# A change to a kernel

A Trainium2 kernel in raw Bass. Each change is traced through the code before it is run; then its result is given, and at the end why.

## The inputs

From the reference program:

~~~python
kernel_name = 'mk_hybrid_d1_jaxref_r8_1fccc2'
~~~

The reference program's inputs, by name, type and shape:

~~~text
L0_attn_a_x: float32 [8, 512, 128]
L0_attn_a_W_qkv: float32 [128, 3072]
L0_attn_a_RF: float32 [16, 64, 64]
L0_attn_a_W_out: float32 [1024, 128]
L0_attn_a_b_out: float32 [128]
L0_attn_b_w_qkvb: float32 [3088, 128]
L0_attn_b_w_o: float32 [128, 1024]
L0_attn_b_ln_g: float32 [128]
L0_attn_b_ln_b: float32 [128]
L0_ffn_Wr: float32 [128, 8]
L0_ffn_W1: float32 [8, 128, 512]
L0_ffn_W2: float32 [8, 512, 128]
~~~

## The kernel

This version passes the check below. Parts that the changes do not touch are left out, as marked.

~~~python
from contextlib import ExitStack
import concourse.bass as bass
from concourse import mybir
F32 = mybir.dt.float32
U32 = mybir.dt.uint32
ALU = mybir.AluOpType
ACT = mybir.ActivationFunctionType
AX_X = mybir.AxisListType.X
P = 128
BATCH, SEQ, DIM = 8, 512, 128
NT = SEQ // P
HEADS, DH = 16, 64
# ... lines 13 to 28 left out
T = BATCH
# ... lines 30 to 32 left out
NTAU = P // BL
# ... lines 34 to 93 left out
        self.before = K.sb(ctx, f"{tag}_before", [P, NT, EXPERTS])
# ... lines 95 to 311 left out
def load_and_fold_weights(K, C, A, inp):
    nc = K.nc
    with ExitStack() as ctx:
# ... lines 315 to 341 left out
        def read_banks(eng, copy, which, limit=None, later=False):
# ... lines 343 to 392 left out
        def _(pool):
# ... lines 394 to 406 left out
            for j in range(4):
                pool.wait_ge(ident_step, 5 + j)
                by_head = A["of_head"][:, :, :].rearrange("p a (e r) -> p a e r", e=2)
                pool.affine_select(out=by_head, in_=by_head, compare_op=ALU.not_equal, fill=1.0, base=-32 * j,
# ... lines 411 to 491 left out
def linear_attention(K, C, A, rows, parts):
    nc = K.nc
    x = C["x"]
    with ExitStack() as ctx:
# ... lines 496 to 806 left out
        def _(dve):
# ... lines 808 to 817 left out
            def scale(t, par, half):
# ... lines 819 to 823 left out
            def body(t, par):
# ... lines 825 to 848 left out
                scale(t, par, 0)
                scale(t, par, 1)
# ... lines 851 to 892 left out
class ExpertLayer:
# ... lines 894 to 966 left out
        e = dve.value_load(self.C["table"][0:1, 1, j:j + 1], min_val=0, max_val=EXPERTS - 1)
        if b >= W1_SLOTS:
            dve.wait_ge(self.F["hid_done"], b - W1_SLOTS + 1)
        dve.tensor_copy(self.w1_now[:, b % W1_SLOTS, :], self.C["w1"][:, bass.ds(e, 1), :].rearrange("p a f -> p (a f)"))\
            .then_inc(self.F["w1_ready"], 1)
    def weigh(self, eng, j):
        b, u = self.slot(j)
        eng.wait_ge(self.F["y_done"], b + 1)
        eng.activation(self.y[:, u, :], self.y_bank[j % 2][:, 0:P], ACT.Copy, scale=self.blk[:, u, DIM:DIM + 1])\
            .then_inc(self.F["y_ready"], 1)
class FinalSum:
    SLOTS = 4
    def __init__(self, K, C, part, parts, out):
        self.x, self.part, self.parts, self.out = C["x"], part, parts, out
        self.part_in = [K.sem(f"part_in{i}") for i in range(self.SLOTS)]
        self.sum_step, self.x_stored = K.sem("sum_step"), K.sem("x_stored")
    def x_of(self, t):
        return self.x[:, t * NT:(t + 1) * NT, :]
    def load(self, sp):
        for t in range(BATCH):
            if t >= self.SLOTS:
                sp.wait_ge(self.sum_step, 2 * (t - self.SLOTS) + 2)
            for k in range(2):
                sp.dma_start(self.part[:, t % self.SLOTS, k, :, :],
                             self.parts.rearrange("(k t g p) c -> k t p g c", k=2, t=BATCH, p=P)[k, t])\
                    .then_inc(self.part_in[t % self.SLOTS], 16)
    def store(self, act):
        for t in range(BATCH):
            act.wait_ge(self.sum_step, 2 * t + 2)
            act.dma_start(self.out[t].rearrange("(g p) c -> p g c", p=P), self.x_of(t)).then_inc(self.x_stored, 16)
        act.wait_ge(self.x_stored, 16 * BATCH)
    def add(self, dve):
        for t in range(BATCH):
            dve.wait_ge(self.part_in[t % self.SLOTS], 32 * (t // self.SLOTS + 1))
            for k in range(2):
                if k:
                    dve.wait_ge(self.sum_step, 2 * t + 1)
                dve.tensor_tensor(self.x_of(t), self.x_of(t), self.part[:, t % self.SLOTS, k, :, :], ALU.add)\
                    .then_inc(self.sum_step, 1)
def delta_memory(K, C, cd, gd, inp, rows, parts, out):
    nc = K.nc
    x = C["x"]
    QH = HEADS // 4
    with ExitStack() as ctx:
        h = K.sb(ctx, "b_h", [P, 2, T, DIM])
        hT = K.sb(ctx, "b_hT", [P, 2, TOK])
        exps = K.sb(ctx, "b_exp", [P, EXPS, 512])
        kq = K.sb(ctx, "b_kq", [P, 2, 2, TOK])
        gram = C["wide"][:, :].rearrange("p (a b k h) -> p a b k h", a=NTAU, b=32, k=2)
        outT = K.sb(ctx, "b_outT", [P, 2, T, 2, DH])
        res = outT[:, 0, :, :, :].rearrange("p t j c -> p t (j c)")
        v = K.sb(ctx, "b_v", [P, NTAU, HD])
        part = v[:, :, :].rearrange("p (g k) c -> p g k c", k=2)
        coef = K.sb(ctx, "b_coef", [P, T, T, 2, HEADS])
        sums = K.sb(ctx, "b_sums", [P, 2, T, 2, HEADS])
        rsum = K.sb(ctx, "b_rsum", [P, T, 2, HEADS])
        den = K.sb(ctx, "b_den", [P, T, 2, HEADS])
        rden = K.sb(ctx, "b_rden", [P, T, 2, HEADS])
        beta = K.sb(ctx, "b_beta", [P, T, HEADS])
        gamma = K.sb(ctx, "b_gamma", [P, T, HEADS])
        key_scale = K.sb(ctx, "b_key_scale", [P, T, HEADS])
        out_scale = K.sb(ctx, "b_out_scale", [P, T, HEADS])
        prod = K.sb(ctx, "b_prod", [P, T, T, HEADS])
        mix = K.sb(ctx, "b_mix", [P, T, T, HEADS])
        mix_tok = K.sb(ctx, "b_mix_tok", [P, NTAU, T, HEADS])
        spread = K.sb(ctx, "b_spread", [P, 2, QH, NTAU, T, T])
        own = K.sb(ctx, "b_own", [P, T])
        own_wide = K.sb(ctx, "b_own_wide", [P, 2, T])
        sums_raw = prod[:, 0:4, :, :].rearrange("p a t h -> p (a t h)").rearrange("p (a t b) -> p a t b", a=2, t=T)
        ln = LayerNorm(K, ctx, "b_ln", T)
        ln_out = LayerNorm(K, ctx, "b_ln_out", T)
        ring = [K.pb(ctx, f"b_ring{i}") for i in range(4)]
        g_bank = [K.pb(ctx, f"b_g{i}") for i in range(2)]
        s_bank = K.pb(ctx, "b_s")
        r_bank = K.pb(ctx, "b_r")
        names = ["h_ready", "hT_full", "hT_ready", "v_full", "v_ready", "kq_full", "exp_ready", "kq_ready",
                 "gram_done", "gram_read0", "gram_read1", "sums_read", "beta_logit", "beta_exp", "solve_step",
                 "gram_stored", "coef_loaded", "mix_ready", "mix_stored", "tok_loaded", "own_step", "bias_set", "spread_built",
                 "mixed_full", "outT_ready", "att_done", "att_read", "normed", "scaled", "x_ready", "parts_added"]
        S = {n: K.sem(f"b_{n}") for n in names}
        part_in = [K.sem(f"b_part_in{g}") for g in range(NG)]
        def x_tile(g, t):
            return x[:, g + t * NG, :]
        def x_group(g):
            return x[:, 0:BATCH * NT, :].rearrange("p (t g) c -> p g t c", g=NG)[:, g, :, :]
        def routed_ids(m, j):
            return C["part_ids"][:, :, :].rearrange("p (t g) k -> p g t k", g=NG)[:, m, 4 * j:4 * j + 4, :]
        def quarter(tokens, j):
            return tokens.rearrange("c (e a f n) -> c e f a n", e=2, f=2, n=BL // 2 * T)[:, j % 2, j // 2, :, :]
        kq_flat = kq[:, :, :, :].rearrange("p a b n -> p (a b n)")
        v_flat = v[:, :, :].rearrange("p a c -> p (a c)")
        F = ExpertLayer.FLOATS
        homes, o = {}, 0
        for name in ("hidT", "blkT", "y"):
            homes[name] = v_flat[:, o:o + F[name]]
            o += F[name]
        SENT = NT * 2 * ROW
        late_sents = [v_flat[:, o + i * SENT:o + (i + 1) * SENT].rearrange("p (n k c) -> p n k c", n=NT, k=2) for i in range(2)]
        homes["w1_now"] = kq_flat[:, 0:F["w1_now"]]
        homes["blk"] = hT[:, :, :].rearrange("p a n -> p (a n)")[:, 0:F["blk"]]
        late_res = kq_flat[:, F["w1_now"]:F["w1_now"] + T * DIM].rearrange("p (t c) -> p t c", t=T)
        router = Router(K, C, ctx, "g_route", r_bank, None, None, rows, late_sents)
        ffn = ExpertLayer(K, C, ctx, "g", 1, rows, parts, homes, (s_bank, g_bank[0]), ring[0:2], ring[2:4])
        block_table = BlockTable(K, C, "g", rows, exps[:, :, :].rearrange("p a n -> p (a n)"),
                                 ((0, B_FULL[0]), B_FULL, (B_FULL[1], BLOCKS)))
        final = FinalSum(K, C, spread[:, :, :, :, :, :].rearrange("p i h a t b -> p (i h a t b)")
                         .rearrange("p (i k g c) -> p i k g c", i=FinalSum.SLOTS, k=2, g=NT), parts, out)
        def route(r):
            m, j = r // 2, r % 2
            router.use(*((r % 2, r // 2) if r < 6 else (r - 4, 0)))
            router.tiles = lambda _: [x_tile(m, 4 * j + n) for n in range(NT)]
            router.ids = lambda _: routed_ids(m, j)
            return r
        def routes_of_mixing(m):
            return (2 * m - 2, 2 * m - 1) if m in (1, 2) else None
        def res_of(m):
            return late_res if m == 2 else res
        def value_bank(k):
            return ring[k % 4 if k < 8 else (k + 2) % 4]
        block = ctx.enter_context(nc.Block())
        def scale_and_add(eng, m, i):
            if i == 0:
                eng.wait_ge(S["normed"], m + 1)
                eng.tensor_tensor(res_of(m), res_of(m), C["ln_g"][:, :].unsqueeze(1).to_broadcast([P, T, DIM]), ALU.mult)\
                    .then_inc(S["scaled"], 1)
            elif i == 1:
                eng.wait_ge(S["scaled"], 2 * m + 1)
                eng.tensor_tensor(res_of(m), res_of(m), C["ln_b"][:, :].unsqueeze(1).to_broadcast([P, T, DIM]), ALU.add)\
                    .then_inc(S["scaled"], 1)
            else:
                eng.wait_ge(S["scaled"], 2 * m + 2)
                eng.tensor_tensor(x_group(m), x_group(m), res_of(m), ALU.add).then_inc(S["x_ready"], 1)
        @block.sync
        def _(sp):
            def store_products(g):
                sp.wait_ge(S["gram_read0"], (g + 1) * PAIRS)
                wait_apart(sp, S["gram_read1"], (g + 1) * PAIRS, K.passed)
                if g > 0:
                    sp.wait_ge(S["coef_loaded"], g * 16)
                for b in range(BL):
                    sp.dma_start(gd.rearrange("(j a b) s n -> j b s a n", j=2, b=T)[b // T, b % T],
                                 gram[b * T:(b + 1) * T, :, (b % 4) * T:(b % 4 + 1) * T, :, :]
                                 .rearrange("p a t k h -> p a (t k h)")).then_inc(S["gram_stored"], 16)
            def load_coef(g):
                wait_apart(sp, S["gram_stored"], (g + 1) * 16 * BL, K.passed)
                if g > 0:
                    sp.wait_ge(S["mix_ready"], g)
                sp.dma_start(coef[:, :, :, :, :].rearrange("p s t k h -> p (s t k h)"), gd.rearrange("b s n -> b (s n)"))\
                    .then_inc(S["coef_loaded"], 16)
            def store_mix(m):
                sp.wait_ge(S["mix_ready"], m + 1)
                if m > 0:
                    wait_apart(sp, S["tok_loaded"], m * 32, K.passed)
                sp.dma_start(cd.rearrange("b s n -> b (s n)"), mix[:, :, :, :].rearrange("p s t h -> p (s t h)"))\
                    .then_inc(S["mix_stored"], 16)
            def load_mix(m):
                wait_apart(sp, S["mix_stored"], (m + 1) * 16, K.passed)
                if m > 0:
                    sp.wait_ge(S["spread_built"], 4 * m)
                for j in range(2):
                    sp.dma_start(mix_tok[j * DH:(j + 1) * DH, :, :, :].rearrange("p a t h -> p a (t h)"),
                                 cd.rearrange("(j a b) s n -> j (b s) a n", j=2, b=T)[j]).then_inc(S["tok_loaded"], 16)
            for g in range(NG):
                for k in range(2):
                    sp.dma_start(part[:, g, k, :].rearrange("p (t c) -> p t c", t=T),
                                 parts.rearrange("(k t g p) c -> k g p t c", k=2, t=T, p=P)[k, g]).then_inc(part_in[g], 16)
            store_products(0)
            load_coef(0)
            for g in range(1, NG):
                store_mix(g - 1)
                load_mix(g - 1)
                store_products(g)
                load_coef(g)
            load_experts(sp, C, inp, C["w_in"][1])
            store_mix(NG - 1)
            load_mix(NG - 1)
            block_table.store_unused(sp)
            wait_apart(sp, block_table.table_ready, 1, K.passed)
            wait_apart(sp, S["v_ready"], 16 * NG, K.passed)
            router.sent_all(sp, (2, 2))
            for j in range(BLOCKS):
                if j == B_FULL[0]:
                    wait_apart(sp, block_table.table_ready, 2, K.passed)
                    router.sent_all(sp, (3, 3))
                elif j == B_FULL[1] - 3:
                    block_table.store_tails(sp)
                elif j == B_FULL[1]:
                    block_table.tails_stored(sp)
                    wait_apart(sp, block_table.table_ready, 3, K.passed)
                    router.sent_all(sp, (3, 3, 1, 1))
                ffn.fetch(sp, j)
            ffn.stored(sp)
            final.load(sp)
        @block.gpsimd
        def _(pool):
            def own_block():
                pool.memset(own_wide[:, :, :], 1.0).then_inc(S["own_step"], 1)
                pool.wait_ge(S["own_step"], 1)
                pool.affine_select(out=own_wide[:, :, :], in_=own_wide[:, :, :], compare_op=ALU.is_gt, fill=0.0, base=1,
                                   pattern=[[-DH, 2], [-T, T]], channel_multiplier=1).then_inc(S["own_step"], 1)
                pool.wait_ge(S["own_step"], 2)
                pool.affine_select(out=own_wide[:, :, :], in_=own_wide[:, :, :], compare_op=ALU.is_gt, fill=0.0, base=T,
                                   pattern=[[DH, 2], [T, T]], channel_multiplier=-1).then_inc(S["own_step"], 1)
                pool.wait_ge(S["own_step"], 3)
                pool.tensor_tensor(own[:, :], own_wide[:, 0, :], own_wide[:, 1, :], ALU.add).then_inc(S["own_step"], 1)
                pool.wait_ge(S["own_step"], 4)
            def root(r):
                router.root(pool, route(r))
            def send(r):
                router.send(pool, route(r))
            ln.root(pool, C["minus_half"], 0)
            own_block()
            ln.root(pool, C["minus_half"], 1)
            ln.root(pool, C["minus_half"], 2)
            ln.root(pool, C["minus_half"], 3)
            ln_out.root(pool, C["minus_half"], 0)
            root(0)
            root(1)
            send(0)
            ln_out.root(pool, C["minus_half"], 1)
            send(1)
            root(2)
            root(3)
            send(2)
            send(3)
            ln_out.root(pool, C["minus_half"], 2)
            root(4)
            root(5)
            ln_out.root(pool, C["minus_half"], 3)
            for j in range(BLOCKS):
                ffn.scatter(pool, j)
                if j == 6:
                    root(6)
                elif j == 9:
                    root(7)
# ... lines 1202 to 1205 left out
        def _(pe):
# ... lines 1207 to 1226 left out
                    elif k >= 4:
                        pe.wait_ge(S["v_ready"], 16 * m + k - 3)
                    pe.matmul(value_bank(k)[:, :], hT[:, m % 2, (k // 2) * P:(k // 2 + 1) * P],
                              C["b_vT"][:, (k % 2) * 512:(k % 2) * 512 + 512], start=True, stop=True)\
                        .then_inc(S["v_full"], 1)
                    if m == 2 and k == 4:
                        routing(routes_of_mixing(1)[1], 2)
                if m == NG - 1:
                    routing(routes_of_mixing(2)[1], 2)
            def routing(r, step):
                if step == 0:
                    router.turn(pe, route(r))
                elif step == 1:
                    router.score(pe, route(r))
                else:
                    router.rank(pe, route(r))
            def keys_and_queries(g):
                pe.wait_ge(S["hT_ready"], 2 * g + 2)
                if g > 0:
                    pe.wait_ge(S["v_ready"], 16 * g)
                    pe.wait_ge(S["sums_read"], g)
                for j in range(4):
                    pe.matmul(s_bank[32 * j:32 * j + 32, 256:512], C["b_betaT"][:, :], quarter(hT[:, g % 2, :], j),
                              start=True, stop=True)
                def project(p):
                    for k in range(4):
                        n = 4 * p + k
                        if n >= 4:
                            pe.wait_ge(S["kq_ready"], 32 * g + n - 3)
                        kind, half = k // 2, k % 2
                        w = C["b_qkT"][:, (1 - kind) * HD + p * P:(1 - kind) * HD + (p + 1) * P]
                        pe.matmul(ring[n % 4][:, :], w, hT[:, g % 2, half * 512:half * 512 + 512], start=True, stop=True)\
                            .then_inc(S["kq_full"], 1)
                def products(p):
                    pe.wait_ge(S["kq_ready"], 32 * g + 4 * p + 4)
                    for kind in range(2):
                        for j in range(4):
                            pe.matmul(s_bank[32 * j:32 * j + 32, 0:256], C["head_ind"][:, kind, p, :],
                                      quarter(kq[:, p % 2, kind, :], j), start=(p == 0 and kind == 0),
                                      stop=(p == PAIRS - 1 and kind == 1), skip_group_check=True)
                    if p >= 1:
                        pe.wait_ge(S["gram_read0"], PAIRS * g + p)
                        pe.wait_ge(S["gram_read1"], PAIRS * g + p)
                    elif g >= 2:
                        pe.wait_ge(S["att_read"], g - 1)
                    wait_apart(pe, S["kq_ready"], 32 * g + 4 * p + 4, K.passed)
                    for a in range(NTAU):
                        for j in range(4):
                            c = (4 * a + j) * 32
                            for hh in range(2):
                                r = slice(hh * DH, (hh + 1) * DH)
                                ins = pe.matmul(g_bank[hh][32 * j:32 * j + 32, a * 64:(a + 1) * 64],
                                                kq[r, p % 2, 0, c:c + 32], kq[r, p % 2, :, c:c + 32], start=True, stop=True)
                    ins.then_inc(S["gram_done"], 1)
                project(0)
                for p in range(PAIRS):
                    if p + 1 < PAIRS:
                        project(p + 1)
                    products(p)
            def mix_values(m):
                grams = min(m + 2, NG)
                pe.wait_ge(S["kq_ready"], 32 * grams)
                pe.wait_ge(S["v_ready"], 16 * (m + 1))
                def project_out(p):
                    if p == 0:
                        pe.wait_ge(S["gram_read0"], PAIRS * grams)
                        pe.wait_ge(S["gram_read1"], PAIRS * grams)
                        if m == NG - 1:
                            pe.wait_ge(S["att_read"], m)
                    pe.wait_ge(S["outT_ready"], 16 * m + 2 * p + 2)
                    for t in range(T):
                        ins = pe.matmul(g_bank[t // 4][:, (t % 4) * P:(t % 4 + 1) * P], outT[:, p % 2, t, :, :],
                                        C["b_oT"][:, p, :], start=(p == 0 and t % 4 == 0),
                                        stop=(p == PAIRS - 1 and t % 4 == 3), skip_group_check=True)
                    ins.then_inc(S["att_done"], 1)
                for p in range(PAIRS):
                    if p % 2 == 0:
                        pe.wait_ge(S["spread_built"], 4 * m + p // 2 + 1)
                    if p >= 2:
                        pe.wait_ge(S["outT_ready"], 16 * m + 2 * p - 2)
                    for a in range(NTAU):
                        for j in range(2):
                            r = slice(j * DH, (j + 1) * DH)
                            for hh in range(2):
                                hd = (2 * p + hh) * DH
                                ins = pe.matmul(ring[(2 * p + j) % 4][hh * DH:(hh + 1) * DH, :]
                                                .rearrange("c (t a b) -> c t a b", t=T, a=NTAU)[:, :, a, :],
                                                v[r, a, hd:hd + DH], spread[r, p // 2 % 2, (2 * p + hh) % QH, a, :, :],
                                                start=True, stop=True)
                            if a == NTAU - 1:
                                ins.then_inc(S["mixed_full"], 1)
                    if p >= 1:
                        project_out(p - 1)
                    if routes_of_mixing(m):
                        first, second = routes_of_mixing(m)
                        if p in (0, 1, 3):
                            routing(first, (0, 1, 3).index(p))
                        elif p in (5, 6):
                            routing(second, p - 5)
                project_out(PAIRS - 1)
            turn(0)
            keys_and_queries(0)
            for m in range(NG):
                values(m)
                if m + 1 < NG:
                    keys_and_queries(m + 1)
                mix_values(m)
            pe.wait_ge(S["sums_read"], NG)
            ffn.turn(pe, 0)
            ffn.weights_loaded(pe)
            ffn.hidden(pe, 0)
            pe.wait_ge(S["att_read"], NG)
            ffn.turn(pe, 1)
            for j in range(BLOCKS):
                if j + 2 < BLOCKS:
                    ffn.turn(pe, j + 2)
                if j + 1 < BLOCKS:
                    ffn.hidden(pe, j + 1)
                ffn.output(pe, j)
                for r, at in ((4, (0, 1, 4)), (5, (7, 8, 11)), (6, (13, 14, 18)), (7, (21, 22, 25))):
                    if j in at:
                        routing(r, at.index(j))
        @block.scalar
        def _(act):
            def turned(g):
                for q in range(2):
                    act.wait_ge(S["hT_full"], 2 * g + q + 1)
                    act.copy(hT[0:DIM - 1, g % 2, :].rearrange("c (b t) -> c t b", t=T)[:, 4 * q:4 * q + 4, :],
                             ring[q][0:DIM - 1, :].rearrange("c (t b) -> c t b", t=4)).then_inc(S["hT_ready"], 1)
            def values(m):
                if m == 0:
                    act.wait_ge(S["parts_added"], 2 * NG)
                for k in range(16):
                    if k == 8 and m + 1 < NG:
                        turned(m + 1)
                    act.wait_ge(S["v_full"], 16 * m + k + 1)
                    act.copy(v[:, k // 2, (k % 2) * 512:(k % 2) * 512 + 512], value_bank(k)[:, :]).then_inc(S["v_ready"], 1)
                    if m == 2 and k == 3:
                        routing(routes_of_mixing(1)[1], 1)
                if m == NG - 1:
                    routing(routes_of_mixing(2)[1], 1)
            def routing(r, step):
                if step == 0:
                    router.turned(act, route(r))
                elif step == 1:
                    router.exponent(act, route(r))
            def keys_and_queries(g):
                def gram_copy(p):
                    act.wait_ge(S["gram_done"], g * PAIRS + p + 1)
                    if p == 0 and g > 0:
                        act.wait_ge(S["gram_stored"], g * 16 * BL)
                    act.copy(gram[:, :, :, :, 2 * p].rearrange("p a b k -> p a k b"),
                             g_bank[0][:, :].rearrange("p (a k b) -> p a k b", a=NTAU, k=2)).then_inc(S["gram_read0"], 1)
                    act.copy(gram[:, :, :, :, 2 * p + 1].rearrange("p a b k -> p a k b"),
                             g_bank[1][:, :].rearrange("p (a k b) -> p a k b", a=NTAU, k=2)).then_inc(S["gram_read1"], 1)
                for n in range(32):
                    act.wait_ge(S["kq_full"], g * 32 + n + 1)
                    if n >= EXPS:
                        act.wait_ge(S["kq_ready"], g * 32 + n + 1 - EXPS)
                    act.activation(exps[:, n % EXPS, :], ring[n % 4][:, :], ACT.Exp, bias=-1.0).then_inc(S["exp_ready"], 1)
                    if n % 4 == 3 and n >= 4:
                        gram_copy(n // 4 - 1)
# ... lines 1389 to 1394 stand in the diff
                    act.wait_ge(S["mixed_full"], 16 * m + n + 1)
                    if j == 0 and p >= 2:
                        act.wait_ge(S["att_done"], PAIRS * m + p - 1)
# ... lines 1398 to 1409 stand in the diff
            for m in range(NG):
                values(m)
                if m + 1 < NG:
                    keys_and_queries(m + 1)
                mix_values(m)
            ffn.turned(act, 0)
            ffn.turned(act, 1)
            ffn.relu(act, 0)
            for j in range(BLOCKS):
                if j + 2 < BLOCKS:
                    ffn.turned(act, j + 2)
                if j + 1 < BLOCKS:
                    ffn.relu(act, j + 1)
                ffn.weigh(act, j)
                for r, at in ((4, (0, 3)), (5, (7, 10)), (6, (13, 17)), (7, (21, 24))):
                    if j in at:
                        routing(r, at.index(j))
            final.store(act)
        @block.vector
        def _(dve):
            steps = [0]
            def then(ins):
                steps[0] += 1
                ins.then_inc(S["solve_step"], 1)
                dve.wait_ge(S["solve_step"], steps[0])
            def h_tiles(g):
                return [h[:, g % 2, t, :] for t in range(T)]
            def statistics(g):
                ln.statistics(dve, [x_tile(g, t) for t in range(T)], g)
            def normalize(g):
                if g >= 2:
                    dve.wait_ge(S["hT_full"], 2 * (g - 1))
                ln.apply(dve, [x_tile(g, t) for t in range(T)], h_tiles(g), g).then_inc(S["h_ready"], 1)
            def unit_sums():
                then(dve.reciprocal(rsum[:, :, :, :], sums[:, 0, :, :, :]))
            def unit_sums_of_rows(m):
                dve.wait_ge(S["coef_loaded"], (m + 1) * 16)
                by_row = coef[:, :, :, :, :].rearrange("p s t k h -> p s (t k) h")
                then(dve.tensor_tensor(by_row, by_row, rsum[:, :, 0, :].unsqueeze(2).to_broadcast([P, T, 2 * T, HEADS]),
                                       ALU.mult))
            def denominators():
                then(dve.tensor_copy(den[:, :, :, :], coef[:, 0, :, :, :]))
                for s in range(1, T - 1):
                    then(dve.tensor_tensor(den[:, s + 1:T, :, :], den[:, s + 1:T, :, :], coef[:, s, s + 1:T, :, :], ALU.add))
                diag = coef[:, :, :, 1, :].rearrange("p s t h -> p (s t) h")[:, T + 1::T + 1, :]
                then(dve.tensor_tensor(den[:, 1:T, 1, :], den[:, 1:T, 1, :], diag, ALU.add))
                then(dve.tensor_tensor(den[:, :, :, :], den[:, :, :, :], rsum[:, :, :, :], ALU.mult))
                then(dve.memset(den[:, 0, 0, :], 1.0))
            def reciprocals():
                then(dve.tensor_scalar(rden[:, :, :, :], den[:, :, :, :], EPS, None, ALU.add))
                then(dve.reciprocal(rden[:, :, :, :], rden[:, :, :, :]))
            def factors(m):
                dve.wait_ge(S["beta_exp"], m + 1)
                then(dve.tensor_scalar(beta[:, :, :], beta[:, :, :], 1.0, None, ALU.add))
                then(dve.reciprocal(beta[:, :, :], beta[:, :, :]))
                then(dve.tensor_tensor(gamma[:, :, :], beta[:, :, :], den[:, :, 0, :], ALU.mult))
                then(dve.tensor_tensor(gamma[:, :, :], gamma[:, :, :], rden[:, :, 0, :], ALU.mult))
                dve.scalar_tensor_tensor(out=out_scale[:, :, :], in0=rden[:, :, 1, :], scalar=SCALE, in1=rsum[:, :, 1, :],
                                         op0=ALU.mult, op1=ALU.mult)
                then(dve.scalar_tensor_tensor(out=key_scale[:, :, :], in0=rden[:, :, 0, :], scalar=-1.0, in1=rsum[:, :, 0, :],
                                              op0=ALU.mult, op1=ALU.mult))
            def scale_keys():
                then(dve.tensor_tensor(coef[:, :, :, 0, :], coef[:, :, :, 0, :], key_scale[:, :, :].unsqueeze(1)
                                       .to_broadcast([P, T, T, HEADS]), ALU.mult))
            def substitute(m, r):
                n = T - r
                if r == T - 1 and m > 0:
                    dve.wait_ge(S["mix_stored"], m * 16)
                then(dve.tensor_tensor(mix[:, r, r:T, :], coef[:, r, r:T, 1, :],
                                       gamma[:, r, :].unsqueeze(1).to_broadcast([P, n, HEADS]), ALU.mult))
                if r == 0:
                    return
                then(dve.tensor_tensor(prod[:, 0:r, r:T, :],
# ... lines 1483 to 1485 left out
            def scale_out():
                dve.tensor_tensor(mix[:, :, :, :], mix[:, :, :, :], out_scale[:, :, :].unsqueeze(1)
                                  .to_broadcast([P, T, T, HEADS]), ALU.mult).then_inc(S["mix_ready"], 1)
            def build(m, q):
                n = 4 * m + q
                if n == 0:
                    dve.wait_ge(S["own_step"], 4)
                dve.wait_ge(S["tok_loaded"], 32 * (m + 1))
                if n >= 2:
                    dve.wait_ge(S["mixed_full"], 4 * (n - 1))
                by_head = mix_tok[:, :, :, :].rearrange("p a t h -> p h (a t)")[:, q * QH:(q + 1) * QH, :]
                dve.tensor_tensor(spread[:, q % 2, :, :, :, :].rearrange("p h a t b -> p h (a t) b"),
                                   by_head.unsqueeze(3).to_broadcast([P, QH, NTAU * T, T]),
                                   own[:, :].unsqueeze(1).unsqueeze(1).to_broadcast([P, QH, NTAU * T, T]), ALU.mult)\
                    .then_inc(S["spread_built"], 1)
# ... lines 1501 to 1517 left out
                elif i < 6 + T:
                    substitute(m, T - 1 - (i - 6))
                else:
                    scale_out()
            def choose(r):
                router.choose(dve, route(r))
            def place(r):
                router.weigh(dve, route(r))
                router.placed(dve, r)
            def route_statistics(r):
                dve.wait_ge(S["x_ready"], r // 2 + 1)
                router.statistics(dve, route(r))
            def route_normalize(r):
                router.normalize(dve, route(r))
            def keys_and_queries(g):
                for n in range(32):
                    dve.wait_ge(S["exp_ready"], g * 32 + n + 1)
                    p, k = n // 4, n % 4
                    if k == 0 and p >= 2:
                        wait_apart(dve, S["gram_done"], g * PAIRS + p - 1, K.passed)
                    dve.scalar_tensor_tensor(out=kq[:, p % 2, k // 2, (k % 2) * 512:(k % 2) * 512 + 512],
                                             in0=exps[:, n % EXPS, :], scalar=1.0, in1=ring[n % 4][:, :],
                                             op0=ALU.min, op1=ALU.max).then_inc(S["kq_ready"], 1)
                    if g == 0 and n in (8, 16, 24):
                        add_parts(n // 8)
                    if g < 2 and n == 26:
                        statistics(g + 1)
                    if g > 0 and n in BESIDE[g]:
                        solve(g - 1, BEFORE[g] + BESIDE[g].index(n))
                    if g > 1:
                        if n in (14, 16, 18):
                            scale_and_add(dve, g - 2, (n - 14) // 2)
                        elif n in (20, 24):
                            route_statistics(2 * g - 4 + (n - 20) // 4)
                        elif n in (22, 26):
                            route_normalize(2 * g - 4 + (n - 22) // 4)
                if g > 0:
                    build(g - 1, 0)
                dve.wait_ge(S["gram_done"], (g + 1) * PAIRS)
                dve.tensor_copy(sums_raw, s_bank[:, :].rearrange("p (a b t) -> p a t b", a=2, t=T)).then_inc(S["sums_read"], 1)
                dve.wait_ge(S["sums_read"], g + 1)
                dve.transpose(sums[:, :, :, :, :].rearrange("p a t k h -> p (a t k h)"),
                              sums_raw.rearrange("p a t b -> p (a t b)")).then_inc(S["beta_logit"], 1)
                dve.wait_ge(S["beta_logit"], g + 1)
                if g > 0:
                    build(g - 1, 1)
            def residual(m):
                dve.wait_ge(S["att_done"], PAIRS * (m + 1))
                for q in range(2):
                    ins = dve.tensor_tensor(res_of(m)[:, 4 * q:4 * q + 4, :], h[:, m % 2, 4 * q:4 * q + 4, :],
                                            g_bank[q][:, :].rearrange("p (t c) -> p t c", t=4), ALU.add)
                ins.then_inc(S["att_read"], 1)
                dve.wait_ge(S["att_read"], m + 1)
            def output_statistics(m):
                ln_out.statistics(dve, [res_of(m)[:, t, :] for t in range(T)], m)
            def output_normalize(m):
                tiles = [res_of(m)[:, t, :] for t in range(T)]
                ln_out.apply(dve, tiles, tiles, m).then_inc(S["normed"], 1)
            def add_parts(g):
                dve.wait_ge(part_in[g], 32)
                for k in range(2):
                    dve.tensor_tensor(x_group(g), x_group(g), part[:, g, k, :].rearrange("p (t c) -> p t c", t=T), ALU.add)\
                        .then_inc(S["parts_added"], 1)
                    dve.wait_ge(S["parts_added"], 2 * g + k + 1)
            dve.memset(hT[3 * DH // 2:P, :, :], 1.0).then_inc(S["bias_set"], 1)
            add_parts(0)
            statistics(0)
            normalize(0)
            dve.memset(mix[:, :, :, :], 0.0)
            router.begin(dve)
            keys_and_queries(0)
            normalize(1)
            for i in range(BEFORE[1]):
# ... lines 1591 to 1598 stand in the diff
            normalize(2)
            statistics(3)
            output_statistics(0)
            output_normalize(0)
# ... lines 1603 to 1610 stand in the diff
            choose(1)
            residual(1)
            normalize(3)
            output_statistics(1)
            place(1)
            for i in range(3, BEFORE[3]):
                solve(2, i)
            output_normalize(1)
# ... lines 1619 to 1626 stand in the diff
            residual(2)
            for i in range(6, SOLVE_PARTS):
                solve(3, i)
            choose(3)
            place(3)
            block_table.part(dve, 0, 0)
            build(3, 0)
            block_table.part(dve, 0, 1)
            build(3, 1)
# ... lines 1636 to 1644 stand in the diff
            for j in range(W1_AHEAD):
                ffn.take(dve, j)
            route_statistics(4)
            route_normalize(4)
            residual(3)
            for j in range(BLOCKS):
                if j + W1_AHEAD < BLOCKS:
                    ffn.take(dve, j + W1_AHEAD)
                if j == 0:
                    route_statistics(5)
                elif j == 1:
                    route_normalize(5)
                elif j == 2:
                    output_statistics(3)
                elif j == 3:
                    choose(4)
                elif j == 5:
                    output_normalize(3)
                elif j == 6:
                    place(4)
                elif j == 7:
                    scale_and_add(dve, 3, 0)
                    scale_and_add(dve, 3, 1)
                elif j == 8:
                    scale_and_add(dve, 3, 2)
                    route_statistics(6)
                elif j == 10:
                    choose(5)
                elif j == 11:
                    route_normalize(6)
                elif j == 12:
                    route_statistics(7)
                elif j == 13:
                    place(5)
                elif j == 14:
                    route_normalize(7)
                elif 15 <= j < 15 + BlockTable.PARTS:
                    block_table.part(dve, 1, j - 15)
                elif j == 19:
                    choose(6)
                elif j == 20:
                    place(6)
                elif j == 24:
                    choose(7)
                elif j == 27:
                    place(7)
                elif 28 <= j < 28 + BlockTable.PARTS:
                    block_table.part(dve, 2, j - 28)
            final.add(dve)
def build(nc, a):
    inp = {"x": a["L0_attn_a_x"], "W_qkv": a["L0_attn_a_W_qkv"], "RF": a["L0_attn_a_RF"], "W_out": a["L0_attn_a_W_out"],
           "b_out": a["L0_attn_a_b_out"], "w_qkvb": a["L0_attn_b_w_qkvb"], "w_o": a["L0_attn_b_w_o"],
           "ln_g": a["L0_attn_b_ln_g"], "ln_b": a["L0_attn_b_ln_b"], "Wr": a["L0_ffn_Wr"], "W1": a["L0_ffn_W1"],
           "W2": a["L0_ffn_W2"]}
    gd = nc.dram_tensor("gram_compact", [P, T, T * 2 * HEADS], F32, kind="Internal").ap()
    cd = nc.dram_tensor("mix_compact", [P, T, T * HEADS], F32, kind="Internal").ap()
    rows = nc.dram_tensor("expert_rows", [UNUSED + P, ROW], F32, kind="Internal").ap()
    parts = nc.dram_tensor("expert_parts", [2 * TOKENS, DIM], F32, kind="Internal").ap()
    with ExitStack() as ctx:
        K = Kernel(nc, ctx)
        C = {
            "x": K.sb(ctx, "x", [P, BATCH * NT + 1, DIM]),
            "ident": K.sb(ctx, "ident", [P, P]),
            "b_out": K.sb(ctx, "b_out", [P, DIM]),
            "ln_g": K.sb(ctx, "ln_g", [P, DIM]),
            "ln_b": K.sb(ctx, "ln_b", [P, DIM]),
            "w_r": K.sb(ctx, "w_r", [P, EXPERTS]),
            "ones": K.sb(ctx, "ones", [P, P]),
            "earlier": K.sb(ctx, "earlier", [P, P]),
            "filler": K.sb(ctx, "filler", [P, ROW]),
            "part_ids": K.sb(ctx, "part_ids", [P, BATCH * NT, 2], U32),
            "block_rows": K.sb(ctx, "block_rows", [P, BLOCKS]),
            "regions": K.sb(ctx, "regions", [P, EXPERTS]),
# ... lines 1718 to 1735 left out
        with ExitStack() as actx:
            A = {
# ... lines 1738 to 1747 left out
def kernel(**inputs):
# ... lines 1749 to 1758 left out
    build(nc, args)
    r = run_bass_kernel_spmd(nc, [arrays], core_ids=[0])
    return r.results[0]["out_x"]
~~~

## The check

Each version is built for the chip and then run in the instruction-level simulator with its race detector on. The run must end, and the outputs must be finite and agree with the reference within bounds. A version can fail by a data race, a semaphore race, a deadlock, NaN or inf, wrong values, a read of memory that it has not written, or a refusal by the build. The simulator fills memory that was never written with NaN and refuses most reads of bytes that still belong to an earlier tile.

## Change 1, to the kernel above

~~~diff
--- before.py
+++ after.py
@@ -1389,6 +1389,15 @@
                 gram_copy(PAIRS - 1)
                 act.wait_ge(S["beta_logit"], g + 1)
                 act.activation(beta[:, :, :], sums[:, 1, :, 0, :], ACT.Exp, scale=-1.0).then_inc(S["beta_exp"], 1)
+            def build(m, q):
+                n = 4 * m + q
+                act.wait_ge(S["tok_loaded"], 32 * (m + 1))
+                act.wait_ge(S["mixed_full"], 4 * (n - 1))
+                by_head = mix_tok[:, :, :, :].rearrange("p a t h -> p h (a t)")[:, q * QH:(q + 1) * QH, :]
+                for b in range(T):
+                    ins = act.activation(spread[:, q % 2, :, :, :, :].rearrange("p h a t b -> p h (a t) b")[:, :, :, b], by_head,
+                                         ACT.Copy, scale=own[:, b:b + 1])
+                ins.then_inc(S["spread_built"], 1)
             def mix_values(m):
                 for n in range(16):
                     p, j = n // 2, n % 2
@@ -1398,12 +1407,15 @@
                     if n == 0 and 0 < m < NG - 1:
                         act.wait_ge(S["x_ready"], m)
                     act.copy(outT[:, p % 2, :, j, :], ring[n % 4][:, :].rearrange("c (t b) -> c t b", t=T)).then_inc(S["outT_ready"], 1)
+                    if j == 1 and p in (1, 3):
+                        build(m, 2 + p // 2)
                     if j == 1 and routes_of_mixing(m):
                         first, second = routes_of_mixing(m)
                         if p in (0, 3):
                             routing(first, p // 3)
                         elif p == 5:
                             routing(second, 0)
+            act.wait_ge(S["own_step"], 4)
             act.wait_ge(S["bias_set"], 1)
             turned(0)
             keys_and_queries(0)
@@ -1591,8 +1603,6 @@
                 solve(0, i)
             keys_and_queries(1)
             solve(1, 0)
-            build(0, 2)
-            build(0, 3)
             for i in range(1, BEFORE[2]):
                 solve(1, i)
             residual(0)
@@ -1603,8 +1613,6 @@
             keys_and_queries(2)
             solve(2, 0)
             choose(0)
-            build(1, 2)
-            build(1, 3)
             place(0)
             solve(2, 1)
             solve(2, 2)
@@ -1619,8 +1627,6 @@
             keys_and_queries(3)
             solve(3, 0)
             choose(2)
-            build(2, 2)
-            build(2, 3)
             place(2)
             for i in range(1, 6):
                 solve(3, i)
@@ -1636,9 +1642,7 @@
             output_statistics(2)
             block_table.part(dve, 0, 2)
             output_normalize(2)
-            build(3, 2)
             block_table.part(dve, 0, 3)
-            build(3, 3)
             for i in range(3):
                 scale_and_add(dve, 2, i)
             dve.wait_ge(C["w_in"][1], 32 * EXPERTS)
~~~

### Trace

1. The hunks, in order.
 - Scalar, after `keys_and_queries`: new `build(m, q)`. It reads `mix_tok` and `own`, writes `spread[:, q % 2]`, waits on `tok_loaded` and `mixed_full`, and increments `spread_built`.
 - Scalar `mix_values`: calls `build(m, 2)` after p=1, j=1 and `build(m, 3)` after p=3, j=1. A wait `own_step >= 4` is added before `turned(0)`.
 - Vector: `build(0, 2)` and `build(0, 3)` removed.
 - Vector: `build(1, 2)` and `build(1, 3)` removed.
 - Vector: `build(2, 2)` and `build(2, 3)` removed.
 - Vector: `build(3, 2)` and `build(3, 3)` removed. DVE keeps q=0 and q=1 for every m.

2. Operands of the new instruction. `by_head` is `[P, QH=4, 64]`, with h innermost in `mix_tok` and sliced by q. The output is `[P, 4, 64]` for a fixed b, with step 8 in `spread`. The scale is `own[:, b:b + 1]`, a `[P, 1]` SBUF operand. The Trainium skill says ACTIVATE takes scale as an immediate or a per-partition pointer, and a Copy with scale multiplies. Each of the T=8 trips writes one b, so all 4*64*8 = 2048 elements of the slot are written, with the value `mix_tok * own[b]` that the DVE product gives. All operands are SBUF fp32. The values agree.

3. Who writes `own` before the ACT reads it? Pool increments `own_step` four times, the fourth on the `tensor_tensor` into `own`. ACT now has `act.wait_ge(S["own_step"], 4)` ahead of all its work. Can that wait hang? Pool runs `ln.root(..., 0)` first, which follows `statistics(0)` on DVE, after `add_parts(0)`, which is fed by SP. None of the printed steps needs ACT. It closes.

4. Slot reuse in `spread`. For m=0, q=2: n=2, so the wait is `mixed_full >= 4`. PE gives two increments per p, hence p=0 and p=1 are done, and those read slot `p // 2 % 2` = 0. The write goes to slot 0. For q=3: n=3, `mixed_full >= 8`, p=2 and p=3 done, slot 1. For m=3, q=3: n=15, wait 56 = 48 + 8, again p=3. The old readers are finished before each ACT write. DVE's next `build(m+1, 0)` has n=4m+4 and waits `mixed_full >= 16m + 12`, so p=4 and p=5, the readers of ACT's q=2, are done.

5. Can the new calls block a cycle? At p=1, j=1 the ACT has already passed `mixed_full >= 16m + 4` for n=3, so `build(m, 2)` passes at once. PE at p=4 waits `spread_built >= 4m + 3`. PE at p=2 runs `project_out(1)`, which needs `outT_ready >= 16m + 4`, given by the ACT copies n=0..3 before the build. ACT's p=2 wait, `att_done >= 8m + 1`, needs `project_out(0)`, which PE runs at p=1. At p=3, `project_out(2)` needs `outT_ready >= 16m + 6`, copies that follow the q=2 build and wait on nothing later. No cycle appears in the printed lines.

6. Who increments `spread_built` now, and in which order? Before, DVE alone gave all 4 per m, in its program order, so count 4m+2 meant q=0 and q=1. Now DVE gives q=0 and q=1, and ACT gives q=2 and q=3. PE waits `pe.wait_ge(S["spread_built"], 4 * m + p // 2 + 1)` at even p: 4m+1, 4m+2, 4m+3, 4m+4. Question: must DVE's q=1 increment precede ACT's q=2 increment?

7. Trace with m=0. DVE runs `build(0, 0)` near the end of `keys_and_queries(1)`; the count becomes 1. It then waits `gram_done`, does `tensor_copy` and `transpose`, waits `beta_logit`, and only then runs `build(0, 1)`. PE, with count 1, passes p=0 and also p=1, since odd p has no `spread_built` wait; both read slot 0. `mixed_full` reaches 4. ACT passed `beta_logit` for its `beta` activation, which orders it after the transpose but not after `build(0, 1)`. It copies n=0..3, then its `build(0, 2)` waits for `tok_loaded >= 32` and `mixed_full >= 4`. Both hold with q=1 unbuilt. ACT's increment can therefore take the count to 2 before DVE's.

8. Is there a hidden edge? `mixed_full >= 4` comes from p=1, which depends on q=0 only. The `x_ready` wait at n=0 applies to m=1 and m=2, and asks for `x_ready >= m`, reached by `scale_and_add` inside `keys_and_queries(m + 1)` at n=18, ahead of `build(m, 0)`. The `att_done` wait comes at p=2, after the call. `routing(first, 0)` at p=0 is `router.turned`, whose body is left out. It exists only for m=1 and m=2, so m=0 and m=3 are untouched by it. No printed line orders DVE q=1 before ACT q=2.

9. Consequence. PE's wait for 4m+2 at p=2 guards slot 1, which DVE's q=1 writes. It can be met by the increment of either DVE q=1 or ACT q=2. If ACT's comes first, PE reads slot 1 while `build(m, 1)` has not written it. For m=3 the window is wider, because `block_table.part(dve, 0, 1)` stands between `build(3, 0)` and `build(3, 1)`. For m=0 the DVE needs one 2048-element product while ACT has `beta`, four bank copies and eight activations, so the usual timing favours DVE. The order is still unenforced.

10. Other waiters on `spread_built`. SP in `load_mix(m)` waits for `4 * m`, the full total of the earlier mixings, and the next builds wait for `tok_loaded` from that load. All four increments are needed there, so that wait stays unambiguous. PE's 4m+3 at p=4 follows PE's own wait for 4m+2 and inherits the same doubt. PE's 4m+1 at p=0 can be met only by DVE q=0, since ACT's q=2 depends on p=1.

11. Weighing. Values, slot reuse, `own` and progress hold. The fault is `spread_built` with two unordered incrementers. It exists already at m=0 on the structure of the waits, whatever the timing. The ambiguous wait at 4m+2 is the first thing a race detector meets; the data race on slot 1 of `spread` is its possible consequence and needs an unusual schedule. The forecast is a semaphore race.

Verdict before the run: it fails with a semaphore race (chance of passing: 8 in 100).

### Result

The version failed with a semaphore race.

~~~text
SemaphoreRace: Activation (I-20739) increments semaphore 213:b_spread_built from 2 to 3 and is not ordered after PE (I-13941)'s wait for it >= 2, which can be met by DVE (I-22134) (incremented it to 2) and also by this update: on hardware the wait may pass after either.
~~~

## Trying a fix

Steps 7 to 9 found this. Activation's 2 to 3 on `b_spread_built` is `build(0, 2)`, DVE's increment to 2 is `build(0, 1)`, and PE's wait for 2 stands at p=2. The repair is to order each Activation increment after the DVE's second.

~~~diff
--- before.py
+++ after.py
@@ -1393,4 +1393,5 @@
                 n = 4 * m + q
                 act.wait_ge(S["tok_loaded"], 32 * (m + 1))
+                act.wait_ge(S["spread_built"], n)
                 act.wait_ge(S["mixed_full"], 4 * (n - 1))
                 by_head = mix_tok[:, :, :, :].rearrange("p a t h -> p h (a t)")[:, q * QH:(q + 1) * QH, :]
~~~

Count 4m+2 now comes from DVE alone, and ACT's later increments follow it. DVE's next mixing stays ordered through SP's wait for 4m+4 and `tok_loaded`. A cycle is unlikely: the new wait sits before n=4, whose `mixed_full` wait already needs PE's p=2 and so DVE's q=1. The remaining risk is left-out router or block table code that leaned on the removed DVE waits. Chance of passing: 88 in 100.

The patched version passed the check.

The run confirms that the one wait removes the race and builds no deadlock; the patched version was not run on a chip. It cures the fault and keeps the move to ACT. An ACT increment ordered after PE's wait for 4m+2 would be safe too. It gives up one overlap: ACT's q=2 products can no longer run while DVE still builds q=1. The wait could instead stand before the last of the eight activations. For q=3 it asks for ACT's own earlier increment, which no run tested alone.

## Why change 1 failed

In the kernel before the change all four increments were DVE's, in one program order, so each intermediate count had one meaning.

The message names the missing order after PE's wait. Either of two orders makes an increment that a `>=` wait did not count safe: after that wait, or after the increments that it counted. The patch supplies the second.

A chip could be harmed: the Trainium skill says engines run in parallel and are ordered only by semaphores, so PE could read slot 1 before DVE wrote it. This was not run on a chip.

The trace in hindsight. Steps 6 to 8 decided it, and they hold. The recount gives 4, 8 and 56 for ACT's `mixed_full` waits, and 16m+12 for DVE's next build, as written. The result settles the doubt about ordering at m=0. Step 8 left `router.turned` unread for m=1 and m=2, which m=0 does not need. The possible stale read of slot 1 in step 9 is not run; the patched version removes it, since p=2 there needs DVE's second increment.

To carry over. When part of a loop's work moves to another engine but keeps incrementing the same semaphore, check every intermediate count waited on: is each increment that the wait does not count ordered after that wait, or after the increments that it counts?
